# A change to a kernel

A Trainium2 kernel in raw Bass. Each change is traced through the code before it is run; then its result is given, and at the end why.

## The inputs

From the reference program:

~~~python
kernel_name = 'mk_gps_d2_gnn_r8_f0ffe3'
~~~

The reference program's inputs, by name, type and shape:

~~~text
x: float32 [3125, 512]
src: int32 [53125]
dst: int32 [53125]
edge_attr_32: float32 [53125, 32]
edge_attr_4: float32 [53125, 4]
L0_gnn_Wk: float32 [512, 512]
L0_gnn_bk: float32 [512]
L0_gnn_Wq: float32 [512, 512]
L0_gnn_bq: float32 [512]
L0_gnn_Wv: float32 [512, 512]
L0_gnn_bv: float32 [512]
L0_gnn_Wff: float32 [512, 512]
L0_gnn_bff: float32 [512]
L0_mix_qkv_w: float32 [1536, 512]
L0_mix_qkv_b: float32 [1536]
L0_mix_out_w: float32 [512, 512]
L0_mix_out_b: float32 [512]
L0_mix_ln_gamma: float32 [512]
L0_mix_ln_beta: float32 [512]
L0_ffn_Wg: float32 [512, 8]
L0_ffn_bg: float32 [8]
L0_ffn_W1: float32 [8, 512, 256]
L0_ffn_b1: float32 [8, 256]
L0_ffn_W2: float32 [8, 256, 512]
L0_ffn_b2: float32 [8, 512]
L1_gnn_W_pre0: float32 [128, 128]
L1_gnn_b_pre0: float32 [128]
L1_gnn_W_pre1: float32 [128, 128]
L1_gnn_W_nd0: float32 [128, 128]
L1_gnn_b_nd0: float32 [128]
L1_gnn_W_nd1: float32 [128, 128]
L1_gnn_W_g1: float32 [256, 256]
L1_gnn_b_g1: float32 [256]
L1_gnn_W_g2: float32 [256, 256]
L1_gnn_b_g2: float32 [256]
L1_gnn_W_f1: float32 [32, 32]
L1_gnn_W_f2: float32 [32, 512]
L1_gnn_W_s1: float32 [384, 32]
L1_gnn_W_s2: float32 [32, 512]
L1_gnn_W_o0: float32 [128, 128]
L1_gnn_b_o0: float32 [128]
L1_gnn_W_o1: float32 [128, 128]
L1_mix_W_qkv: float32 [1536, 512]
L1_mix_W_proj: float32 [512, 512]
L1_mix_b_proj: float32 [512]
L1_ffn_Wg: float32 [512, 16]
L1_ffn_bg: float32 [16]
L1_ffn_We: float32 [16, 512, 512]
L1_ffn_be: float32 [16, 512]
~~~

## The kernel

This version passes the check below. Parts that the changes do not touch are left out, as marked.

~~~python
from contextlib import ExitStack
import concourse.bass as bass
from concourse import mybir
F32 = mybir.dt.float32
I32 = mybir.dt.int32
I16 = mybir.dt.int16
BF16 = mybir.dt.bfloat16
F16 = mybir.dt.float16
ALU = mybir.AluOpType
ACT = mybir.ActivationFunctionType
AX = mybir.AxisListType.X
RMAX = bass.bass_isa.ReduceOp.max
P = 128
N = 3125
D = 512
NT = -(-N // P)
NP = NT * P
# ... lines 18 to 22 left out
U = 5
NB = NT // U
H = 8
DH = D // H
KC = D // P
# ... lines 28 to 36 left out
HID = 32
# ... lines 38 to 54 left out
DW = 3 * P + HID
SW = 3 * P + D
def need(eng, sem, value):
    if isinstance(value, int) and value <= 0:
        return
    eng.wait_ge(sem, value)
# ... lines 61 to 73 left out
class Stage:
# ... lines 75 to 84 left out
    def sb(self, name, shape, dt=F32):
        return self.ctx.enter_context(self.nc.sbuf_tensor(f"{self.name}_{name}", shape, dt))
    def ps(self, name, shape, dt=F32):
        return self.ctx.enter_context(self.nc.psum_tensor(f"{self.name}_{name}", shape, dt))
    def sem(self, name):
        self.sems.append(self.nc.alloc_semaphore(name=f"{self.name}_{name}"))
        return self.sems[-1]
class Steps:
    def __init__(self, eng, sem, per_pass):
        self.eng, self.sem, self.per_pass, self.base, self.k = eng, sem, per_pass, 0, 0
# ... lines 95 to 103 left out
def norm_factors(vec, s_step, at, keep, tmp, eps=1e-5):
# ... lines 105 to 244 left out
def front0(nc, io, keep):
    with Stage(nc, "f0") as s:
# ... lines 247 to 252 left out
        xn, xh, xnT, xhT = s.sb("xn", [P, 2, D]), s.sb("xh", [P, 2, D]), s.sb("xnT", [P, 3, D]), s.sb("xhT", [P, 2, D])
# ... lines 254 to 266 left out
        s_xn, s_xh, s_tp, s_xT, s_xhT, s_mm, s_rows = (s.sem(n) for n in (
            "normed", "normed_twice", "transposed", "xT", "xhT", "products", "rows"))
        s_store = [s.sem(f"rows_out{w}") for w in range(3)]
# ... lines 270 to 277 left out
        s_mix, s_y, s_e, s_el, s_v, s_kv, s_q, s_end = (s.sem(n) for n in (
            "mixer_products", "sums", "exps", "elu", "values", "kv", "q_out", "blocks"))
# ... lines 280 to 283 left out
        with nc.Block() as block:
            @block.sync
            def _(sp):
# ... lines 287 to 299 left out
                def node_tile(n, k):
                    need(sp, s_mix, 3 * (n - 1))
                    sp.dma_start(xin[:, k, :], io["xhT"][n]).then_inc(s_x[k], 16)
                def tables(i):
                    for j in range(U):
                        n = U * i + j
                        sp.wait_ge(s_xhT, n + 1)
                        sp.dma_start(io["xhT"][n], xhT[:, (0, 1, 0, 1, 1)[j], :]).then_inc(s_hstore[(0, 1, 0, 1, 1)[j]], 16)
# ... lines 308 to 452 left out
            def _(act):
                act.wait_ge(s_gb, 32)
                def tables(i):
                    for j in range(U):
# ... lines 457 to 459 left out
                        act.activation(xnT[:, (0, 1, 0, 1, 2)[j], :], tpn[:], ACT.Copy).then_inc(s_xT, 1)
# ... lines 461 to 465 left out
                        for c in range(KC):
                            cols = slice(P * c, P * (c + 1))
                            ins = act.activation(xhT[:, (0, 1, 0, 1, 1)[j], cols], tph[:, cols], ACT.Identity,
# ... lines 469 to 484 left out
                act.activation(loc_l[:], tph[0:ST // 4, :].rearrange("c (k p) -> c k p", k=4), ACT.Copy).then_inc(s_loc_l, 1)
# ... lines 486 to 488 left out
            def _(pe):
# ... lines 490 to 558 left out
                def sums(b, last):
# ... lines 560 to 566 left out
                def mix(i, k):
                    b = 2 * i + k
                    queries(b, k, i)
                    if not (isinstance(b, int) and b == 0):
                        sums(b - 1, False)
# ... lines 572 to 579 left out
                sums(NT - 2, False)
# ... lines 581 to 587 left out
                sums(NT - 1, True)
# ... lines 589 to 593 left out
def attend0(nc, io, keep):
    with Stage(nc, "s0") as s:
# ... lines 596 to 619 left out
        s_away, s_same, s_first, s_last, s_sum, s_add = (s.sem(n) for n in (
            "distances", "same", "first_heads", "last_heads", "sums", "added"))
# ... lines 622 to 629 left out
        with nc.Block() as block:
# ... lines 631 to 744 left out
            def _(act):
# ... lines 746 to 773 left out
                def message(t):
                    act.wait_ge(s_exp, t // 4 + 1)
                    act.wait_ge(s_g[t % R], 16 * (t // R + 1))
                    for h in range(VH, H):
                        rows = kv[:, t % R, D + DH * h:D + DH * (h + 1)]
                        ins = act.activation(rows, rows, ACT.Copy, scale=weights(t)[:, h:h + 1])
                    ins.then_inc(s_last, 1)
                def soften(i, k):
                    if k == 0:
                        act.wait_ge(s_pf, i + 1)
                        need(act, s_hid, i)
                        act.activation(pre[:], pz[:], ACT.Copy).then_inc(s_pre, 1)
# ... lines 786 to 815 left out
            def _(pe):
# ... lines 817 to 844 left out
                def sums(t):
# ... lines 846 to 855 left out
                for t in range(ST + SUM):
# ... lines 857 to 867 left out
                    if t >= SUM:
                        sums(t - SUM)
# ... lines 870 to 891 left out
def merge0(nc, io, keep):
    with Stage(nc, "g0") as s:
# ... lines 894 to 905 left out
        with nc.Block() as block:
# ... lines 907 to 968 left out
            def _(act):
                act.dma_start(w_out[:], io["w_out0"].rearrange("(c p) n -> p c n", p=P)).then_inc(s_w, 16)
                act.dma_start(W[:], io["w_ff"].rearrange("(c p) n -> p c n", p=P)).then_inc(s_w, 16)
                def normalizers(i, j):
# ... lines 973 to 975 left out
                    act.activation(zq[:, n % 2, :], pn[n % 2][:], ACT.Copy, bias=1e-8).then_inc(s_zq, 1)
                def turned(i, j):
# ... lines 978 to 980 left out
                    act.activation(aT[:, j, :], tpa[n % 2][:], ACT.Copy).then_inc(s_aT, 1)
                act.wait_ge(s_kv, 1)
                act.activation(kvT[:], pk[1][:], ACT.Copy).then_inc(s_kvT, 1)
                normalizers(0, 0)
                turned(0, 0)
                for c in range(KC):
                    act.wait_ge(s_kw, c + 1)
                    act.activation(kvw[:, c, :], pk[c % 2][:], ACT.Copy).then_inc(s_kvw, 1)
# ... lines 989 to 996 left out
            def _(pe):
                def sums(i, j):
# ... lines 999 to 1011 left out
                sums(0, 0)
# ... lines 1013 to 1018 left out
                def body(i):
                    for j in range(U):
                        n = U * i + j
                        nxt = (i + (j + 1) // U, (j + 1) % U)
                        if not last_tile(n):
                            sums(*nxt)
# ... lines 1025 to 1051 left out
def gates0(nc, io, keep):
    with Stage(nc, "r0") as s:
        RING = 2 * U
# ... lines 1055 to 1069 left out
        with ExitStack() as early:
            xT = early.enter_context(nc.sbuf_tensor("r0_xT", [P, 2, KC, U * P], F32))
# ... lines 1072 to 1077 left out
        s_w, s_up, s_xn, s_tp, s_xT, s_l, s_lT, s_g, s_e, s_v = (s.sem(n) for n in (
            "weights", "constants", "normed", "transposed", "xT", "logits", "logitsT", "turned", "exps", "steps"))
        s_const, s_p, s_total, s_cnt, s_hot, s_in, s_x = (s.sem(n) for n in (
            "ones", "place_steps", "expert_totals", "expert_counts", "one_hots", "tokens_put", "expert_weights"))
        s_row = [s.sem(f"row_out{k}") for k in range(RING)]
        with nc.Block() as block:
            @block.sync
            def _(sp):
# ... lines 1086 to 1091 left out
                for n in range(NT):
                    sp.wait_ge(s_xn, n + 1)
                    sp.dma_start(io["xn"][P * n:P * (n + 1), :], xn[:, n % RING, :]).then_inc(s_row[n % RING], 16)
# ... lines 1095 to 1100 left out
                for k in range(RING):
                    sp.wait_ge(s_row[k], 16 * len(range(k, NT, RING)))
                sp.wait_ge(s_x, 16 * (2 * NX0 + 2))
            @block.vector
            def _(vec):
                vec.memset(ones[:], 1.0).then_inc(s_const, 1)
                vec.memset(zero[:], 0.0)
                for n in range(NT):
                    k = n % RING
                    need(vec, s_tp, n - RING + 1)
                    need(vec, s_row[k], 16 * (n // RING))
# ... lines 1112 to 1211 left out
            def _(act):
                act.wait_ge(s_w, 48)
                for i in range(NB):
                    for j in range(U):
                        act.wait_ge(s_tp, U * i + j + 1)
                        need(act, s_l, 2 * (i - 1))
                        act.activation(xT[:, i % 2, :, P * j:P * (j + 1)], tp[j][:].rearrange("p (c n) -> p c n", c=KC),
                                       ACT.Copy).then_inc(s_xT, 1)
# ... lines 1220 to 1226 left out
            def _(pe):
                pe.wait_ge(s_w, 48)
                for i in range(NB):
# ... lines 1230 to 1238 left out
                    for h in range(2):
                        q = 2 * i + h
                        need(pe, s_lT, q)
                        for c in range(KC):
                            ins = pe.matmul(pl[:, 0:GW], wg[:, c, :], xT[:, i % 2, c, GW * h:GW * (h + 1)],
# ... lines 1244 to 1263 left out
def experts0(nc, io, keep):
    with Stage(nc, "e0") as s:
        FC = QF // P
        RX, RY = 6, 4
        xrow, xT = s.sb("xrow", [P, RX, D]), s.sb("xT", [P, 2, D])
        pre, hid, hT = (s.sb(n, [P, 2, QF]) for n in ("pre", "hid", "hT"))
        y = s.sb("y", [P, RY, D])
        tp, py = ([s.ps(f"{n}{k}", [P, D]) for k in range(2)] for n in ("tp", "py"))
# ... lines 1272 to 1280 left out
        s_tp, s_xT, s_h, s_pre, s_hid, s_tg, s_hT, s_mm, s_y = (s.sem(n) for n in (
            "transposed", "xT", "hidden", "biased", "gelus", "gelusT", "hT", "products", "rows"))
        with nc.Block() as block:
# ... lines 1284 to 1345 left out
                        second(n - 2)
                    if n < 2 * EB:
                        counts(n, 1)
                    if n == 2 * EB:
                        vec.wait_ge(s_cnt, ET)
                        lead_rows(vec, s_lead, keep.src, count, spare, go, leads)
            @block.scalar
            def _(act):
                def turned(n):
                    act.wait_ge(s_tp, n + 1)
                    need(act, s_h, n - 1)
                    act.activation(xT[:, n % 2, :], tp[n % 2][:], ACT.Copy).then_inc(s_xT, 1)
                def gelu(n):
                    act.wait_ge(s_pre, n + 1)
                    need(act, s_tg, n - 1)
                    act.activation(hid[:, n % 2, :], pre[:, n % 2, :], ACT.Gelu_apprx_tanh).then_inc(s_hid, 1)
                def hiddenT(n):
                    act.wait_ge(s_tg, n + 1)
                    need(act, s_mm, n - 1)
                    act.activation(hT[:, n % 2, :], tg[n % 2][:, 0:QF], ACT.Copy).then_inc(s_hT, 1)
                turned(0)
                for n in range(XS + 1):
                    if n >= 1:
                        gelu(n - 1)
                    if n + 1 < XS:
                        turned(n + 1)
                    if n >= 1:
                        hiddenT(n - 1)
            @block.tensor
            def _(pe):
                expert = []
                def turn(n):
                    pe.wait_ge(s_x[n % RX], 16 * (n // RX + 1))
                    need(pe, s_xT, n - 1)
                    for c in range(KC):
                        cols = slice(P * c, P * (c + 1))
                        ins = pe.transpose(tp[n % 2][:, cols], xrow[:, n % RX, cols], keep.ident[:])
                    ins.then_inc(s_tp, 1)
                def hidden(n):
                    if n % 4 == 0:
                        expert.extend(expert_regs(nc, mybir.EngineType.PE, keep, n))
                    pe.wait_ge(s_xT, n + 1)
                    need(pe, s_pre, n - 1)
                    for c in range(KC):
                        ins = pe.matmul(ph[n % 2][:, 0:QF], xT[:, n % 2, P * c:P * (c + 1)], keep.w1[:, expert[n], c, :],
                                        start=c == 0, stop=c == KC - 1)
                    ins.then_inc(s_h, 1)
                def turn_hidden(n):
                    pe.wait_ge(s_hid, n + 1)
                    need(pe, s_hT, n - 1)
                    for f in range(FC):
                        cols = slice(P * f, P * (f + 1))
                        ins = pe.transpose(tg[n % 2][:, cols], hid[:, n % 2, cols], keep.ident[:])
                    ins.then_inc(s_tg, 1)
                def output(n):
                    pe.wait_ge(s_hT, n + 1)
                    need(pe, s_y, n - 1)
                    for f in range(FC):
                        ins = pe.matmul(py[n % 2][:], hT[:, n % 2, P * f:P * (f + 1)], keep.w2[:, expert[n], f, :],
                                        start=f == 0, stop=f == FC - 1)
                    ins.then_inc(s_mm, 1)
                turn(0)
                for n in range(XS + 2):
                    if n + 1 < XS:
                        turn(n + 1)
                    if n < XS:
                        hidden(n)
                    if 1 <= n <= XS:
                        turn_hidden(n - 1)
                    if n >= 2:
                        output(n - 2)
def tables1(nc, io, keep):
    with Stage(nc, "t1") as s:
        GN, HW = U * P, U * P // 2
        w_pre0, w_pre1, w_nd0, w_nd1 = (s.sb(n, [P, P]) for n in ("w_pre0", "w_pre1", "w_nd0", "w_nd1"))
        w_g1, w_g2 = s.sb("w_g1", [P, 2, 2 * P]), s.sb("w_g2", [P, 2, 2 * P])
        b_g, b_pre0, b_nd0 = s.sb("b_g", [P, 2, 2]), s.sb("b_pre0", [P, 1]), s.sb("b_nd0", [P, P])
        w_s = s.sb("w_s", [P, 2, HID])
        xn = s.sb("xn", [P, U, D])
        xT = s.sb("xT", [P, 2, KC, GN])
# ... lines 1426 to 1432 stand in the diff
        s_w, s_wab = s.sem("weights"), s.sem("folded")
        s_xn, s_res, s_tp, s_xT, s_p0, s_p0T, s_pr, s_drow = (s.sem(n) for n in (
# ... lines 1435 to 1441 stand in the diff
        s_back = [s.sem(f"row_back{k}") for k in range(RG)]
        s_a0, s_a1, s_stats, s_v, s_r = (s.sem(n) for n in (
            "first_added", "second_added", "stats", "norm_steps", "roots"))
        NORM = STATS + 3
        ROUT = 64
        LOADS = 11
        with nc.Block() as block:
            @block.sync
            def _(sp):
                sp.dma_start(w_s[:, 0], io["w_s1"][0:P, :]).then_inc(s_w, 16)
                sp.dma_start(w_s[:, 1], io["w_s1"][P:2 * P, :]).then_inc(s_w, 16)
                for dst, src in ((w_pre0, io["w_pre0"][:, :]), (w_pre1, io["w_pre1"][:, :]), (b_pre0, io["b_pre0"][:, :]),
                                 (w_g1, io["w_g1"].rearrange("(c p) n -> p c n", p=P))):
                    sp.dma_start(dst[:], src).then_inc(s_w, 16)
                by_s = io["srow"].rearrange("(t p) w -> p t w", p=P)
                by_d = io["drow"].rearrange("(t p) w -> p t w", p=P)
                sums = io["acc1"][0][0:NP, :].rearrange("(t p) w -> p t w", p=P)
                def body(i):
                    for j in range(U):
# ... lines 1461 to 1475 stand in the diff
                    for j in range(U):
                        n = U * i + j
                        for k in range(2):
                            need(pool, s_a1 if k else s_a0, n - U + 1)
                            pool.indirect_dma_start(
                                back[:, 2 * j + k, :], None, io["ys"],
                                bass.IndirectOffsetOnAxis(ap=keep.pos[:, k, n:n + 1], axis=0),
                            ).then_inc(s_back[2 * j + k], 16)
                for i in range(NB):
                    gathers(i)
            @block.vector
            def _(vec):
                def add(n, k):
                    vec.wait_ge(s_back[2 * (n % U) + k], 16 * (n // U + 1))
                    if k == 1:
                        vec.wait_ge(s_a0, n + 1)
                    vec.scalar_tensor_tensor(keep.X[:, n, :], back[:, 2 * (n % U) + k, :], keep.gates[:, k, n:n + 1], keep.X[:, n, :],
                                             ALU.mult, ALU.add).then_inc(s_a1 if k else s_a0, 1)
                def factors(i):
                    g, nodes = Kept(), slice(U * i, U * (i + 1))
                    g.stats, g.mean, g.rstd = keep.stats[:, nodes, :], keep.mean[:, nodes], keep.rstd[:, nodes]
                    return g
                def back_rows(i):
                    for j in range(U + 2):
                        n = U * i + j
                        if j < U:
                            add(n, 0)
                        if 1 <= j <= U:
                            add(n - 1, 1)
                        if j >= 2:
                            vec.wait_ge(s_a1, n - 1)
                            vec.bn_stats(keep.stats[:, n - 2, :], keep.X[:, n - 2, :]).then_inc(s_stats, 1)
                    vec.wait_ge(s_stats, U * (i + 1))
                    norm_factors(vec, s_v, NORM * i, factors(i), tmp)
                def inverse_roots(i):
                    nodes = slice(U * i, U * (i + 1))
                    vec.wait_ge(s_r, i + 1)
                    vec.reciprocal(keep.rstd[:, nodes], keep.rstd[:, nodes]).then_inc(s_v, 1)
                    vec.wait_ge(s_v, NORM * i + STATS + 1)
                    vec.tensor_scalar(resid[:, 0, nodes], keep.rstd[:, nodes], 1.0, None, ALU.add).then_inc(s_v, 1)
                    vec.scalar_tensor_tensor(resid[:, 1, nodes], keep.mean[:, nodes], -1.0, keep.rstd[:, nodes],
                                             ALU.mult, ALU.mult).then_inc(s_v, 1)
                def normed(i):
                    for j in range(U):
                        n = U * i + j
                        need(vec, s_tp, n - U + 1)
                        vec.tensor_scalar(xn[:, j, :], keep.X[:, n, :], keep.mean[:, n:n + 1], keep.rstd[:, n:n + 1],
                                          ALU.subtract, ALU.mult).then_inc(s_xn, 1)
                def square_sums(i):
                    vec.wait_ge(s_sq, i + 1)
                    vec.tensor_tensor(sq[:, 0, :], sq[:, 0, :], sq[:, 1, :], ALU.add).then_inc(s_sum, 1)
                    vec.wait_ge(s_sum, 2 * i + 1)
                    vec.tensor_tensor(sq[:, 0, :], sq[:, 0, :], sq[:, 2, :], ALU.add).then_inc(s_sum, 1)
# ... lines 1529 to 1537 stand in the diff
                normed(0)
                back_rows(1)
                vec.wait_ge(s_w, 16 * LOADS)
                vec.tensor_tensor(w_s[:, 0, :], w_s[:, 0, :], w_s[:, 1, :], ALU.add).then_inc(s_wab, 1)
                square_sums(0)
                inverse_roots(1)
                def body(i):
                    if i + 1 < NB:
                        vec.wait_ge(s_v, NORM * (i + 2))
                        normed(i + 1)
                    if i + 2 < NB:
                        back_rows(i + 2)
                    vec.wait_ge(s_g2T, 4 * (i + 1))
                    need(vec, s_nd, U * i)
                    vec.tensor_tensor(gated[:], xT[:, i % 2, 1:4, :], g2[:, 1, :].unsqueeze(1).broadcast_to([P, 3, GN]),
                                      ALU.mult).then_inc(s_x1, 1)
                    for j in range(U):
                        node_row(i, j)
                        if j == 1 and i + 1 < NB:
                            square_sums(i + 1)
                    if i + 2 < NB:
                        inverse_roots(i + 2)
                for i in range(NB):
                    body(i)
            @block.scalar
            def _(act):
                for dst, src in ((b_g[:], io["b_g"][:, :, :]), (b_nd0[:], io["b_nd0"][:, :]),
                                 (w_g2[:], io["w_g2"].rearrange("(c p) n -> p c n", p=P)),
                                 (w_nd0[:], io["w_nd0"][:, :]), (w_nd1[:], io["w_nd1"][:, :])):
                    act.dma_start(dst, src).then_inc(s_w, 16)
                def roots(i):
                    act.wait_ge(s_v, NORM * i + STATS)
                    act.activation(keep.rstd[:, U * i:U * (i + 1)], keep.rstd[:, U * i:U * (i + 1)], ACT.Sqrt).then_inc(s_r, 1)
                def turned(i):
                    need(act, s_xout, 16 * U * (i - 1))
                    need(act, s_x1, i - 1)
                    for j in range(U):
                        act.wait_ge(s_tp, U * i + j + 1)
                        act.activation(xT[:, i % 2, :, P * j:P * (j + 1)], tp[j % 2][:].rearrange("p (c n) -> p c n", c=KC),
                                       ACT.Copy).then_inc(s_xT, 1)
                    act.wait_ge(s_xT, U * (i + 1))
                    need(act, s_n1, i)
                    act.activation(sq[:], xT[:, i % 2, 1:4, :], ACT.Square).then_inc(s_sq, 1)
                def norms(i):
                    act.wait_ge(s_sum, 2 * (i + 1))
                    need(act, s_g1, 4 * i)
                    act.activation(n1[:], sq[:, 0, :], ACT.Sqrt, scale=1.0 / 3.0).then_inc(s_n1, 1)
                def residuals(i):
                    act.wait_ge(s_v, NORM * (i + 1))
                    for j in range(U):
                        n = U * i + j
                        act.wait_ge(s_xn, n + 1)
                        act.activation(keep.X[:, n, :], keep.X[:, n, :], ACT.Identity, bias=resid[:, 1, n:n + 1],
                                       scale=resid[:, 0, n:n + 1]).then_inc(s_res, 1)
                roots(0)
                turned(0)
                norms(0)
                roots(1)
                residuals(0)
                act.wait_ge(s_w, 16 * LOADS)
                def body(i):
                    need(act, s_pr, U * i)
                    for h in range(2):
                        act.wait_ge(s_p0, 2 * i + h + 1)
                        act.activation(p0[:, HW * h:HW * (h + 1)], pr[h][:, 0:HW], ACT.Identity, bias=b_pre0[:]).then_inc(s_p0T, 1)
                    need(act, s_g2, 4 * i)
                    for k in range(4):
                        f, h = k // 2, k % 2
# ... lines 1606 to 1615 stand in the diff
                        act.wait_ge(s_g2, 4 * i + k + 1)
                        act.activation(g2[:, f, HW * h:HW * (h + 1)], pg[k][:, 0:HW], ACT.Identity,
                                       bias=b_g[:, 1, f:f + 1]).then_inc(s_g2T, 1)
                    if i + 1 < NB:
                        turned(i + 1)
                        norms(i + 1)
                        if i + 2 < NB:
                            roots(i + 2)
                        residuals(i + 1)
                for i in range(NB):
                    body(i)
            @block.tensor
            def _(pe):
                def turns(i):
                    for j in range(U):
                        n = U * i + j
                        pe.wait_ge(s_xn, n + 1)
                        need(pe, s_xT, n if j == 0 else n - 1)
                        for c in range(KC):
                            x = xn[:, j, 0:P] if c == 0 else xn[:, j, P:D].rearrange("p (u c) -> p c u", c=3)[:, c - 1, :]
                            ins = pe.transpose(tp[j % 2][:, P * c:P * (c + 1)], x, keep.ident[:])
                        ins.then_inc(s_tp, 1)
                def scalars(i):
                    pe.wait_ge(s_xT, U * (i + 1))
                    need(pe, s_row, U * i)
                    for h in range(2):
                        pe.matmul(pr[h][:, 0:HW], w_pre0[:], xT[:, i % 2, 0, HW * h:HW * (h + 1)], start=True, stop=True).then_inc(s_p0, 1)
                def hidden(i):
                    need(pe, s_g2T, 4 * i)
                    for k in range(4):
                        f, h = k // 2, k % 2
                        half = slice(HW * h, HW * (h + 1))
                        pe.matmul(pg[k][:, 0:HW], w_g1[:, 0, P * f:P * (f + 1)], xT[:, i % 2, 0, half], start=True, stop=False)
                        if k == 0:
                            pe.wait_ge(s_n1, i + 1)
                        pe.matmul(pg[k][:, 0:HW], w_g1[:, 1, P * f:P * (f + 1)], n1[:, half], start=False, stop=True).then_inc(s_g1, 1)
                def destinations(i):
                    pe.wait_ge(s_p0T, 2 * (i + 1))
                    for j in range(U):
                        n = U * i + j
                        if j >= 2:
                            pe.wait_ge(s_drow, n - 1)
                        cols = slice(P * j, P * (j + 1))
                        for c in range(3):
                            pe.matmul(pr[j % 2][:, P * c:P * (c + 1)], xT[:, i % 2, 1 + c, cols], w_pre1[:], start=True, stop=True)
                        pe.matmul(pr[j % 2][:, 3 * P:DW], p0[:, cols], w_s[:, 0, :], start=True, stop=True).then_inc(s_pr, 1)
                def gates(i):
                    pe.wait_ge(s_g1T, 4 * (i + 1))
                    for k in range(4):
                        f, h = k // 2, k % 2
                        half = slice(HW * h, HW * (h + 1))
                        pe.matmul(pg[k][:, 0:HW], w_g2[:, 0, P * f:P * (f + 1)], g1[:, 0, half], start=True, stop=False)
                        pe.matmul(pg[k][:, 0:HW], w_g2[:, 1, P * f:P * (f + 1)], g1[:, 1, half], start=False, stop=True).then_inc(s_g2, 1)
                def sources(i):
                    pe.wait_ge(s_x1, i + 1)
                    pe.wait_ge(s_drow, U * (i + 1))
                    for j in range(U):
                        n = U * i + j
                        if j >= 2:
                            pe.wait_ge(s_row, n - 1)
                        cols = slice(P * j, P * (j + 1))
                        pe.matmul(pr[j % 2][:, 0:P], g2[:, 0, cols], w_nd0[:], start=True, stop=True)
                        for c in range(3):
                            ins = pe.matmul(pr[j % 2][:, P * (c + 1):P * (c + 2)], gated[:, c, cols], w_nd1[:], start=True, stop=True)
                        ins.then_inc(s_nd, 1)
                turns(0)
                pe.wait_ge(s_w, 16 * LOADS)
                pe.wait_ge(s_wab, 1)
                for i in range(NB):
                    scalars(i)
                    hidden(i)
                    destinations(i)
                    gates(i)
                    if i + 1 < NB:
                        turns(i + 1)
                    sources(i)
def edges1(nc, io, keep):
    with Stage(nc, "m1") as s:
        S, R, B = 12, 4, 4
        SD = EH
# ... lines 1696 to 1702 left out
        xT, q, key = s.sb("xT", [P, 2, D]), s.sb("q", [P, D]), s.sb("key", [P, D])
# ... lines 1704 to 1711 left out
        srow, drow = s.sb("srow", [P, S, SW]), s.sb("drow", [P, SD, DW])
# ... lines 1713 to 1726 left out
        s_prod, s_ip, s_ipT, s_h, s_soft, s_hid, s_wm, s_wf, s_w2, s_xs, s_st, s_away, s_same, s_msg, s_seg, s_row = (s.sem(n) for n in (
            "pair_products", "inner", "innerT", "hidden_sums", "soft_steps", "hidden", "weight_products", "factors", "edge_weights", "scaled",
            "steps", "distances", "same", "messages", "sums", "rows"))
# ... lines 1730 to 1749 left out
        with nc.Block() as block:
            @block.sync
            def _(sp):
# ... lines 1753 to 1759 left out
                def node_in(m, h):
# ... lines 1761 to 1766 left out
                    sp.dma_start(xT[:, m % 2, cols], io["xhT"][n][:, cols]).then_inc(s_x[m % 2], 16)
# ... lines 1768 to 1789 left out
            def _(pool):
                def gather(b, k):
# ... lines 1792 to 1794 left out
                    for n, row, table in ((0, drow[:, k % SD, :], io["drow"]), (1, srow[:, (EU * b + k) % S, :], io["srow"])):
# ... lines 1796 to 1799 left out
                def scatter(b, k):
                    t = EU * b + k
                    pool.wait_ge(s_row, t + 1)
# ... lines 1803 to 1826 left out
            def _(vec):
# ... lines 1828 to 1837 left out
                def pair(b, k):
                    vec.wait_ge(s_g[(EU * b + k) % S], 32 * ((EU * b + k) // S + 1))
                    vectors = drow[:, k % SD, 0:3 * P]
                    vec.tensor_tensor(vectors, vectors, srow[:, (EU * b + k) % S, 0:3 * P], ALU.mult).then_inc(s_prod, 1)
# ... lines 1842 to 1846 left out
                def message(b, k):
# ... lines 1848 to 1850 left out
                    x0 = srow[:, (EU * b + k) % S, 3 * P:4 * P]
# ... lines 1852 to 1945 left out
            def _(act):
# ... lines 1947 to 1956 left out
                def scaled(b, k):
# ... lines 1958 to 1960 left out
                    act.activation(xs[:, par, :], srow[:, (EU * b + k) % S, 3 * P:SW], ACT.Copy, scale=sh[:, t, 0:1])
                    for c in range(3):
                        ins = act.activation(xd[:, par, P * c:P * (c + 1)], srow[:, (EU * b + k) % S, P * (4 + c):P * (5 + c)], ACT.Copy,
                                             scale=sh[:, t, 1 + c:2 + c])
                    ins.then_inc(s_xs, 1)
                def factor(b, k):
                    t, par = EU * b + k, k % 2
                    act.wait_ge(s_wm, t + 1)
                    act.activation(w[:, par, :], pwf[par][:], ACT.Copy).then_inc(s_wf, 1)
                def turn(b, k):
# ... lines 1971 to 1973 left out
                    act.activation(ipT[:], pip[:], ACT.Copy).then_inc(s_ipT, 1)
                    act.activation(near[:].rearrange("p (n c) -> p n c", n=B), drow[:, k % SD:k % SD + B, 3 * P:DW],
                                   ACT.Copy).then_inc(s_near, 1)
# ... lines 1977 to 1997 left out
                def rows(b, k):
# ... lines 1999 to 2001 left out
                    act.activation(out[:, k % R, :], pm[:], ACT.Copy).then_inc(s_row, 1)
                def mixer(b, k):
                    h, j = slot(b, k)
                    n = kv_node(h)
                    if n is not None and j == 6:
                        act.wait_ge(s_px, PX * n + 2)
                        act.wait_ge(s_val, n + 1)
                        act.activation(val[:, :, 0:P], px[:].rearrange("p (c n) -> p c n", c=KC), ACT.Copy).then_inc(s_val, 1)
                    if h == FOLD and j == 3:
                        act.wait_ge(s_turn, 1)
                        act.activation(kvT[:], px[:], ACT.Copy).then_inc(s_kvT, 1)
                    c = SLOTS * (h - FOLD) + j - 5
                    if 0 <= c < KC:
                        act.wait_ge(s_kw, c + 1)
                        act.activation(kvw[:, c, :], px[:], ACT.Copy).then_inc(s_kvw, 1)
                    n = q_node(h)
                    if n is not None and j == 4:
                        act.wait_ge(s_pn, n + 1)
                        need(act, s_ps, n)
                        act.activation(px[0:H, 0:P], px[0:H, 0:P], ACT.Copy, bias=1e-6).then_inc(s_zq, 1)
# ... lines 2022 to 2050 left out
            def _(pe):
                pe.wait_ge(s_pre, 2)
                def inner(b, k):
# ... lines 2054 to 2057 left out
                    for c in range(3):
                        ins = pe.matmul(pip[:, P * (k % B):P * (k % B + 1)], drow[:, k % SD, P * c:P * (c + 1)], keep.ident[:],
# ... lines 2060 to 2098 left out
                def rows(n, chunks, first):
                    m = n % 2
                    for c in chunks:
                        ins = pe.matmul(px[:], xT[:, m, P * c:P * (c + 1)], W[:, c, first:first + D], start=c == 0, stop=c == KC - 1)
                    if chunks[-1] == KC - 1:
                        ins.then_inc(s_px, 1)
                def query(n, j):
                    m = (NT + n) % 2
                    if j in (1, 2):
# ... lines 2108 to 2112 left out
                        for k in (2 * (j - 1), 2 * (j - 1) + 1):
                            for c in range(KC):
                                ins = pe.matmul(px[:, P * k:P * (k + 1)], W[:, c, P * k:P * (k + 1)], xT[:, m, P * c:P * (c + 1)],
# ... lines 2116 to 2158 left out
                def sums(b, k):
# ... lines 2160 to 2162 left out
                    need(pe, s_row, t)
# ... lines 2164 to 2170 left out
                def body(b):
                    for k in range(EU):
                        if there := at(b, k + 1):
                            weights(*there)
                        if there := at(b, k - 1):
                            sums(*there)
# ... lines 2177 to 2183 left out
                sums(EB - 1, EU - 1)
def merge1(nc, io, keep):
    with Stage(nc, "g1") as s:
# ... lines 2187 to 2193 left out
        with nc.Block() as block:
# ... lines 2195 to 2231 left out
            def _(act):
                act.dma_start(w_o0[:], io["w_o0"][:, :]).then_inc(s_w, 16)
                act.dma_start(w_o1[:], io["w_o1"][:, :]).then_inc(s_w, 16)
                def turned(i, j):
# ... lines 2236 to 2238 left out
                    act.activation(aT[:, j, :], tpa[n % 2][:], ACT.Copy).then_inc(s_aT, 1)
# ... lines 2240 to 2272 left out
def route1(nc, io, keep):
    with Stage(nc, "r1") as s:
        xn, xT = s.sb("xn", [P, U, D]), s.sb("xT", [P, U, D])
        sums = s.sb("sums", [P, NT, KC])
# ... lines 2277 to 2280 left out
        s_w, s_f, s_xn, s_tp, s_xT, s_sum, s_mean, s_l, s_st, s_e = (s.sem(n) for n in (
            "weights", "valid_factors", "normed", "transposed", "xT", "sums", "mean", "logits", "steps", "exps"))
        s_out = [s.sem(f"xT_out{j}") for j in range(U)]
        with nc.Block() as block:
            @block.sync
            def _(sp):
# ... lines 2287 to 2289 left out
                def body(i):
                    for j in range(U):
                        sp.wait_ge(s_xT, U * i + j + 1)
                        sp.dma_start(io["xhT"][U * i + j], xT[:, j, :]).then_inc(s_out[j], 16)
# ... lines 2294 to 2297 left out
            def _(act):
                def body(i):
                    for j in range(U):
# ... lines 2301 to 2304 left out
                        act.activation(xT[:, j, :], tp[j % 2][:], ACT.Copy).then_inc(s_xT, 1)
# ... lines 2306 to 2309 left out
            def _(vec):
                vec.tensor_tensor(keep.rstd[:], keep.rstd[:], keep.valid[:], ALU.mult).then_inc(s_f, 1)
                vec.wait_ge(s_f, 1)
                def body(i):
# ... lines 2314 to 2318 left out
                    for j in range(U):
                        n = U * i + j
                        vec.wait_ge(s_xT, n + 1)
                        vec.tensor_reduce(sums[:, n, :], xT[:, j, :].rearrange("p (c n) -> p c n", c=KC), AX, ALU.add).then_inc(s_sum, 1)
# ... lines 2323 to 2327 left out
                st.did(vec.tensor_reduce(mean[:], sums[:].rearrange("p t c -> p c t"), AX, ALU.add))
# ... lines 2329 to 2370 left out
def linear1(nc, io, keep):
    with Stage(nc, "l1") as s:
        W, be = s.sb("w", [P, KC, D]), s.sb("be", [P, D])
        xT, y, out = s.sb("xT", [P, U, D]), s.sb("y", [P, U, D]), s.sb("out", [P, U, D])
# ... lines 2375 to 2378 left out
        with nc.Block() as block:
            @block.sync
            def _(sp):
# ... lines 2382 to 2384 left out
                def body(i):
                    for j in range(U):
                        n = U * i + j
                        need(sp, s_mm, n - U + 1)
                        sp.dma_start(xT[:, j, :], io["xhT"][n]).then_inc(s_x[j], 16)
                passes(sp, NB, body)
            @block.tensor
            def _(pe):
                pe.wait_ge(s_w, 32)
                def body(i):
                    for j in range(U):
# ... lines 2396 to 2398 left out
                        for c in range(KC):
                            ins = pe.matmul(pout[j][:], xT[:, j, P * c:P * (c + 1)], W[:, c, :], start=c == 0, stop=c == KC - 1)
# ... lines 2401 to 2429 left out
def program(nc, io, stop=99):
    with Stage(nc, "keep") as s:
# ... lines 2432 to 2445 left out
        with Stage(nc, "keep0") as s0:
# ... lines 2447 to 2449 left out
            with ExitStack() as early:
                keep.sort.rec = early.enter_context(nc.sbuf_tensor("sort_rec", [P, ET, 2], I32))
                keep.sort.key, keep.sort.idx, keep.sort.hi, keep.sort.lane = (
                    early.enter_context(nc.sbuf_tensor(f"sort_{n}", [P, ET], I32)) for n in ("key", "idx", "hi", "lane"))
# ... lines 2454 to 2484 left out
def layouts(a, np):
# ... lines 2486 to 2496 left out
    return {
# ... lines 2498 to 2542 left out
        "b_nd0": bc(a["L1_gnn_b_nd0"]),
# ... lines 2544 to 2561 left out
SCRATCH = {
    "xhT": [NT, P, D],
# ... lines 2564 to 2569 left out
    "srow": [NP, SW],
    "drow": [NP, DW],
    "hid_f": [EB, P, D],
}
def tensors(nc, arrays):
    io = {name: nc.dram_tensor(f"in_{name}", v.shape, mybir.dt.from_np(v.dtype), kind="ExternalInput").ap()
          for name, v in arrays.items()}
    for name, shape in SCRATCH.items():
        io[name] = nc.dram_tensor(f"mid_{name}", shape, F32, kind="Internal").ap()
    io["acc1"] = [nc.dram_tensor(f"mid_acc1{k}", [ACCR, D], F32, kind="Internal").ap() for k in range(NACC)]
# ... lines 2580 to 2594 left out
~~~

## The check

Each version is built for the chip and then run in the instruction-level simulator with its race detector on. The run must end, and the outputs must be finite and agree with the reference within bounds. A version can fail by a data race, a semaphore race, a deadlock, NaN or inf, wrong values, a read of memory that it has not written, or a refusal by the build. The simulator fills memory that was never written with NaN and refuses most reads of bytes that still belong to an earlier tile. The race detector takes semaphore waits and drains, with what follows from them, as order. Queue order serves between TensorE's matmuls and transposes, except in the row-tile case below; on another engine it does not order a compute instruction's write after an earlier compute instruction's read, whatever the distance. It also counts as data races, when nothing orders them, two engines on one PSUM bank and 32-partition quadrant, reads included; two matmuls from different row tiles of one tiling mode into one bank and quadrant; and two Pool instructions in which different Q7 cores both read or both write the same 16 partitions, the cores being counted from each operand's start partition. A wait on an engine's compute instruction covers its earlier compute instructions. Most reads of SBUF or PSUM bytes last written under another tensor's name are refused, padding included.

## Change 1, to the kernel above

~~~diff
--- before.py
+++ after.py
@@ -1426,7 +1426,7 @@
         sq, gated = s.sb("sq", [P, 3, GN]), s.sb("gated", [P, 3, GN])
         n1, p0 = s.sb("n1", [P, GN]), s.sb("p0", [P, GN])
         g1, g2 = s.sb("g1", [P, 2, GN]), s.sb("g2", [P, 2, GN])
-        srow, drow = s.sb("srow", [P, U, D]), s.sb("drow", [P, U, DW])
+        srow, drow = s.sb("srow", [P, 2, U, D]), s.sb("drow", [P, 2, U, DW])
         tp = [s.ps(f"tp{k}", [P, D]) for k in range(2)]
         pr = [s.ps(f"pr{k}", [P, D]) for k in range(2)]
         pg = [s.ps(f"pg{k}", [P, D]) for k in range(4)]
@@ -1435,7 +1435,7 @@
             "normed", "residual", "transposed", "xT", "scalars", "scalarsT", "projections", "destination_rows"))
         s_sq, s_sum, s_n1, s_g1, s_g1T, s_g2, s_g2T, s_x1, s_nd, s_row = (s.sem(n) for n in (
             "squares", "square_sums", "norms", "hidden", "hiddenT", "gates", "gatesT", "gated", "node_rows", "rows"))
-        s_xout, s_rout = s.sem("xT_out"), s.sem("rows_out")
+        s_xout, s_rout = s.sem("xT_out"), [s.sem(f"rows_out{k}") for k in range(2)]
         RG = 2 * U
         back, tmp = s.sb("back", [P, RG, D]), s.sb("tmp", [P, 2, U])
         resid = s.sb("resid", [P, 2, NT])
@@ -1461,15 +1461,16 @@
                         sp.wait_ge(s_xT, U * i + j + 1)
                         sp.dma_start(io["xhT"][U * i + j].rearrange("p (c n) -> p c n", c=KC), xT[:, i % 2, :, P * j:P * (j + 1)]).then_inc(s_xout, 16)
                     sp.wait_ge(s_drow, U * (i + 1))
-                    sp.dma_start(by_d[:, U * i:U * (i + 1), :], drow[:]).then_inc(s_rout, 16)
-                    sp.dma_start(by_s[:, U * i:U * (i + 1), 0:3 * P], drow[:, :, 0:3 * P]).then_inc(s_rout, 16)
+                    sp.dma_start(by_d[:, U * i:U * (i + 1), :], drow[:, i % 2]).then_inc(s_rout[i % 2], 16)
+                    sp.dma_start(by_s[:, U * i:U * (i + 1), 0:3 * P], drow[:, i % 2, :, 0:3 * P]).then_inc(s_rout[i % 2], 16)
                     sp.wait_ge(s_row, U * (i + 1))
-                    sp.dma_start(by_s[:, U * i:U * (i + 1), 3 * P:SW], srow[:]).then_inc(s_rout, 16)
-                    sp.dma_start(sums[:, U * i:U * (i + 1), :], srow[:]).then_inc(s_rout, 16)
+                    sp.dma_start(by_s[:, U * i:U * (i + 1), 3 * P:SW], srow[:, i % 2]).then_inc(s_rout[i % 2], 16)
+                    sp.dma_start(sums[:, U * i:U * (i + 1), :], srow[:, i % 2]).then_inc(s_rout[i % 2], 16)
                 for i in range(NB):
                     body(i)
                 sp.wait_ge(s_xout, 16 * NT)
-                sp.wait_ge(s_rout, ROUT * NB)
+                for k in range(2):
+                    sp.wait_ge(s_rout[k], ROUT * len(range(k, NB, 2)))
             @block.gpsimd
             def _(pool):
                 def gathers(i):
@@ -1529,9 +1530,9 @@
                 def node_row(i, j):
                     vec.wait_ge(s_nd, U * i + j + 1)
                     if j == 0:
-                        need(vec, s_rout, ROUT * i)
-                    vec.tensor_tensor(srow[:, j, 0:P], pr[j % 2][:, 0:P], b_nd0[:], ALU.add)
-                    vec.tensor_copy(srow[:, j, P:D], pr[j % 2][:, P:D]).then_inc(s_row, 1)
+                        need(vec, s_rout[i % 2], ROUT * (i // 2))
+                    vec.tensor_tensor(srow[:, i % 2, j, 0:P], pr[j % 2][:, 0:P], b_nd0[:], ALU.add)
+                    vec.tensor_copy(srow[:, i % 2, j, P:D], pr[j % 2][:, P:D]).then_inc(s_row, 1)
                 back_rows(0)
                 inverse_roots(0)
                 vec.wait_ge(s_v, NORM)
@@ -1606,10 +1607,10 @@
                         act.wait_ge(s_g1, 4 * i + k + 1)
                         act.activation(g1[:, f, HW * h:HW * (h + 1)], pg[k][:, 0:HW], ACT.Silu,
                                        bias=b_g[:, 0, f:f + 1]).then_inc(s_g1T, 1)
-                    need(act, s_rout, ROUT * i)
+                    need(act, s_rout[i % 2], ROUT * (i // 2))
                     for j in range(U):
                         act.wait_ge(s_pr, U * i + j + 1)
-                        act.activation(drow[:, j, :], pr[j % 2][:, 0:DW], ACT.Copy).then_inc(s_drow, 1)
+                        act.activation(drow[:, i % 2, j, :], pr[j % 2][:, 0:DW], ACT.Copy).then_inc(s_drow, 1)
                     need(act, s_nd, U * i)
                     for k in range(4):
                         f, h = k // 2, k % 2
~~~

### Trace

1. The diff, in order.
 - `srow` becomes `[P, 2, U, D]` and `drow` becomes `[P, 2, U, DW]` (SBUF).
 - `s_rout` becomes two semaphores, `rows_out0` and `rows_out1`.
 - The four row DMAs on `sp` read slot `i % 2` and increment `s_rout[i % 2]`.
 - The end wait is split by parity.
 - `node_row` on `vec` waits on `s_rout[i % 2]` at `ROUT * (i // 2)` and writes `srow[:, i % 2, j]`.
 - `act` waits on the same value and writes `drow[:, i % 2, j, :]`.
 - No PSUM tensor, `xT` line or `s_xout` line is altered.

2. Space. U=5, D=512 and DW=416, so `srow` gains 10240 bytes per partition and `drow` gains 8320, 18560 together. The printed tensors of the stage come to about 126 KB after the change: `xT` 20480, `back` 20480, `srow` 20480, `drow` 16640, `sq`/`gated` 15360, `xn` 10240, `g1`/`g2` 10240, `n1`/`p0` 5120, and weights and small ones about 7200. If `keep.X` is 25 × 2048 = 51200, the sum is about 177 KB against 208 KiB usable. The remaining `keep` tensors are left out, so the total cannot be closed. Nothing printed puts it over.

3. Shapes. `drow[:, i % 2]` is `[P, 5, 416]` against `by_d[:, 5i:5i+5, :]`, which is the same shape. `drow[:, i % 2, :, 0:3 * P]` is `[P, 5, 384]`. `srow[:, i % 2]` is `[P, 5, 512]`, matching columns 384 to 896 of `by_s` and the 512 columns of `sums`. Dim 0 stays the partition throughout. The engine writes keep their engines and widths.

4. Are all bytes written before the DMAs read them? At i=1, `act` writes `drow[:, 1, 0..4]` and increments `s_drow` to 10; `sp` waits for `U * (i + 1)` = 10. `vec` writes both halves of `srow[:, 1, j]`, and the increment on the second write covers the first; `sp` waits for `s_row` 10. Every DMA reads the slot of its own pass, so no unwritten byte is read.

5. Does the slot wait cover reuse? At i=2 the wait is `s_rout[0] >= 64`, the four DMAs of pass 0. At i=3 it is `s_rout[1] >= 64`, pass 1. At i=12 it is `s_rout[0] >= 384`, passes 0, 2, ..., 10. At i=24 (NB=5 means the last pass is really i=4, since NT=25 and NB=25//5=5; the i=12 and i=24 trips do not exist) the figure must be replaced, as in the next step.

6. Correction with NB=5: trips are i=0..4. Waits are 0, 0, 64 on slot 0, 64 on slot 1 and 128 on slot 0. The end waits are 64 × 3 = 192 and 64 × 2 = 128. These agree with passes 0, 2, 4 and 1, 3.

7. Can later increments meet these row waits early? At i=2 the `drow` DMAs of pass 2 issue only after `s_drow >= 15`, and those writes follow `act`'s wait for 64. So when `vec` waits for 64, any increment of pass 2 comes after 64 was already complete. The two new semaphores are clean.

8. PSUM `pr`. Removing a whole pass of lag on `act` could let PE or `act` run into `vec`'s reads of `pr`. PE `scalars(i)` has `need(pe, s_row, U * i)`, so pass i-1's node rows are read out first. `destinations(i)` waits on `s_p0T` and then on `s_drow`; `sources(i)` waits on `s_drow >= U * (i + 1)`. Those do not depend on `s_rout`.

9. `g1`, `g2`, `p0`. Writes of `p0` follow `s_pr >= U * i`; `g1` follows `s_g2 >= 4 * i`; `g2` follows `s_nd >= U * i`, which lies behind `s_x1` and hence behind `vec`'s read of `g2`. None leaned on the removed wait.

10. What else did the old `need(act, s_rout, ROUT * i)` carry? In pass i it required all row DMAs through pass i-1. On `sp` these are issued after the five `xhT` DMAs of pass i-1. The Trainium skill's DMA page states that a semaphore increment is a strongly ordered write, landing after every earlier write from that SDMA engine, and that a DMA with 128 partitions outermost uses all 16 engines. So a full row count meant that the earlier `xhT` DMAs had finished too.

11. Who uses that? `turned(i + 1)` later in the same `act` pass has `need(act, s_xout, 16 * U * (i - 1))` with its own index. Take `turned(2)`, called in pass 1. It overwrites `xT[:, 0]`, read by the `xhT` DMAs of pass 0, and waits for `s_xout >= 80`. Old code: pass 1 had already waited for `s_rout >= 64`, so pass 0's `xhT` transfers had landed and 80 was settled.

12. New code in pass 1: `need(act, s_rout[1], 0)` emits nothing. Before `turned(2)`, `sp` may have passed `s_row >= 5` and begun pass 1: `sp.wait_ge(s_xT, 6)` onward is met, since `turned(1)` ran in pass 0. Its five `xhT` DMAs increment the same single `s_xout`. Can pass 1's increments help reach 80 while one of pass 0's has not landed? The skill's DMA page says exactly this of two DMAs in flight on one semaphore: early engine completions of the later one fill the count, and completion is not FIFO per issuing engine.

13. Does another line order pass 0's `xhT` transfers before `turned(2)`? The other waits of `act` there are `s_x1 >= 1`, `s_tp`, `s_pr`, `s_g2` and `s_nd`, all fed by engines. `node_row(0)` and `node_row(1)` on `vec` wait for 0. `sp` itself waits only on `s_drow` and `s_row`. None comes from those DMAs. At `turned(3)` in pass 2, `act` knows only of pass 0's rows (`s_rout[0] >= 64`) and needs pass 1's `xhT`; `turned(4)` is alike.

14. Weighing. The slots, shapes and row counts hold. The one opened place is `s_xout >= 80`, `>= 160` and `>= 240`, which increments from two passes in flight can now meet; the overwrite of `xT` behind it is then unordered too. The ambiguous wait comes ahead of the overwrite. The doubt is whether the detector keeps DMAs of one queue in order, in which case the change would pass. A semaphore race on `s_xout` is the forecast.

Verdict before the run: it fails with a semaphore race (chance of passing: 41 in 100).

### Result

The version failed with a semaphore race.

~~~text
SemaphoreRace: Activation (I-38489) waits for semaphore $120 t1_xT_out >= 80, which can be met by SP (I-37668) (incremented it to 16), SP (I-37670) (incremented it to 32), SP (I-37672) (incremented it to 48), SP (I-37674) (incremented it to 64), SP (I-37676) (incremented it to 80) and also by SP (I-37684) (incremented it to 96), SP (I-37686) (incremented it to 112), SP (I-37688) (incremented it to 128), SP (I-37690) (incremented it to 144), SP (I-37692) (incremented it to 160): on hardware the wait may pass after either.
~~~

## Trying a fix

Steps 11, 12 and 14 found it. `t1_xT_out >= 80` is the wait of `turned(2)`; increments 16 to 80 are pass 0's five `xhT` DMAs, 96 to 160 pass 1's. The repair counts `xhT` transfers per `xT` slot.

~~~diff
--- before.py
+++ after.py
@@ -1436,5 +1436,5 @@
         s_sq, s_sum, s_n1, s_g1, s_g1T, s_g2, s_g2T, s_x1, s_nd, s_row = (s.sem(n) for n in (
             "squares", "square_sums", "norms", "hidden", "hiddenT", "gates", "gatesT", "gated", "node_rows", "rows"))
-        s_xout, s_rout = s.sem("xT_out"), [s.sem(f"rows_out{k}") for k in range(2)]
+        s_xout, s_rout = ([s.sem(f"{n}{k}") for k in range(2)] for n in ("xT_out", "rows_out"))
         RG = 2 * U
         back, tmp = s.sb("back", [P, RG, D]), s.sb("tmp", [P, 2, U])
@@ -1460,5 +1460,5 @@
                     for j in range(U):
                         sp.wait_ge(s_xT, U * i + j + 1)
-                        sp.dma_start(io["xhT"][U * i + j].rearrange("p (c n) -> p c n", c=KC), xT[:, i % 2, :, P * j:P * (j + 1)]).then_inc(s_xout, 16)
+                        sp.dma_start(io["xhT"][U * i + j].rearrange("p (c n) -> p c n", c=KC), xT[:, i % 2, :, P * j:P * (j + 1)]).then_inc(s_xout[i % 2], 16)
                     sp.wait_ge(s_drow, U * (i + 1))
                     sp.dma_start(by_d[:, U * i:U * (i + 1), :], drow[:, i % 2]).then_inc(s_rout[i % 2], 16)
@@ -1469,5 +1469,6 @@
                 for i in range(NB):
                     body(i)
-                sp.wait_ge(s_xout, 16 * NT)
+                for k in range(2):
+                    sp.wait_ge(s_xout[k], 16 * U * len(range(k, NB, 2)))
                 for k in range(2):
                     sp.wait_ge(s_rout[k], ROUT * len(range(k, NB, 2)))
@@ -1571,5 +1572,5 @@
                     act.activation(keep.rstd[:, U * i:U * (i + 1)], keep.rstd[:, U * i:U * (i + 1)], ACT.Sqrt).then_inc(s_r, 1)
                 def turned(i):
-                    need(act, s_xout, 16 * U * (i - 1))
+                    need(act, s_xout[i % 2], 16 * U * (i // 2))
                     need(act, s_x1, i - 1)
                     for j in range(U):
~~~

`turned(2)`, `turned(3)` and `turned(4)` wait for 80, 80 and 160 on their own slot. The next increments there need `s_xT` from the same `turned`, hence follow its wait. End counts are 240 and 160. One more semaphore is allocated and no SBUF. A second fault hidden behind the first is the remaining risk; the `pr` and row waits traced above show none. Chance of passing: 92 in 100.

The patched version passed the check.

The run confirms that counting `xhT` transfers per slot closes the reported race, and the check found no second fault behind it; it was not run on a chip. The patch cures the fault: the count itself is unambiguous, and `turned(i)` still asks for passes 0 to i-2 of its own slot's parity. The double-buffered rows stay, no overlap is given up, and one more semaphore is used.

## Why change 1 failed

The rule comes from the message and from the Trainium skill's DMA page: two DMAs in flight on one semaphore can fill a count before the earlier one has landed. The old row wait in `act`'s pass protected these lines; `sp` issued pass 0's row DMAs after its `xhT` DMAs.

On a chip. A chip could therefore overwrite `xT[:, 0]` while it is still being stored; harm is possible, not run.

The trace in hindsight. Steps 10 to 13 decided it, and the result settles step 14's doubt: sharing one queue does not keep the two passes' increments on `s_xout` apart. Step 1 is false to the letter in that no `s_xout` line is altered: the line that allocates `s_xout` and `s_rout` is in the diff, though `s_xout` itself stays as it was. Step 5 is false in its trip i=12 with a count of 384: NB is 5 and i ends at 4, as the step itself then says, and step 6 gives the right trips and counts. Step 14 is right that 80, 160 and 240 are all open: for the last, `turned(4)` runs in pass 3, after `s_rout[1] >= 64`, and needs passes 0 to 2, while pass 3's `xhT` DMAs are already released. Step 13 is false in "`sp` itself waits only on `s_drow` and `s_row`", since it also waits on `s_xT`, and its list for `act` omits `s_p0` and `s_g1`; all three are fed by engines, so its conclusion holds. Step 2 rested on left-out `keep` tensors. The unordered `xT` overwrite that step 14 adds is closed in the patched version by the per-slot wait.

To carry over. When a change loosens a DMA completion wait, check which other waits on DMA semaphores, on that engine or on one that follows it, it had already settled. Such a wait is now open if its semaphore also gets an increment that it does not count and that is ordered neither after the wait nor after the increments that it counts.
